# A change to a kernel

A Trainium2 kernel in raw Bass. Each change is traced through the code before it is run; then its result is given, and at the end why.

## The inputs

From the reference program:

~~~python
kernel_name = 'mk_vit_tower_cls_d1_tok_img256_r4_5b6f8b'
~~~

The reference program's inputs, by name, type and shape:

~~~text
x: float32 [64, 1, 112, 112]
cls_tok: float32 [1, 1, 64]
L0_tok_W: float32 [7, 64]
L0_tok_b: float32 [64]
L0_attn_qkv_w: float32 [192, 64]
L0_attn_qkv_b: float32 [192]
L0_attn_proj_w: float32 [64, 64]
L0_attn_proj_b: float32 [64]
L0_attn_logit_scale: float32 [8]
L0_attn_mlp1_w: float32 [96, 2]
L0_attn_mlp1_b: float32 [96]
L0_attn_mlp2_w: float32 [8, 96]
L0_attn_mlp2_b: float32 [8]
L0_ffn_Wq_pk: float32 [64, 512]
L0_ffn_pk_keys: float32 [2, 64, 8, 32]
L0_ffn_Wq: float32 [64, 512]
L0_ffn_keys_table: float32 [32768, 64]
L0_ffn_values_table: float32 [32768, 64]
L0_ffn_Wo: float32 [512, 64]
~~~

## The kernel

This version passes the check below. Parts that the changes do not touch are left out, as marked.

~~~python
from contextlib import ExitStack
import numpy as np
import concourse.bass as bass
from concourse import mybir
F32 = mybir.dt.float32
F32R = mybir.dt.float32r
ALU = mybir.AluOpType
ACT = mybir.ActivationFunctionType
AX = mybir.AxisListType
B, IMG, C = 64, 112, 64
GRID = 8
L = GRID * GRID + 1
H, HD = 8, 8
META = 96
NK, DK, TOPK = 64, 32, 16
NB = 8
T = NB * L
ITERS = B // NB
HALF = T // 2
TT, NT = T // 5, 5
CH = NK * NK // 128
UNITS = 2 * CH
SLOTS = UNITS // 2
RING = 6
R0 = 4
R1 = 3
NCAND = R0 * TOPK + (TOPK - R0) * R1
LOWEST = -3.0e38
MASKED = -1.0e30
EXP_CAP = 80.0
ROUNDING = 2.0 ** -20
EPS = 1e-5
SCALE2 = float(C) ** -0.5
ROWS = 24
MAPS, TOK, LN1, QK, VAL, NRM, ATT = ROWS + 2, ROWS + 4, ROWS + 6, ROWS + 17, ROWS + 21, ROWS + 23, ROWS + 32
TASKS, PERIOD = 2 * NB, 6
PROJ = ATT + TASKS * PERIOD + 11
LN2 = PROJ + 4
def shape_constants():
    def resize(n):
        scale = n / GRID
        x = (np.arange(GRID) + 0.5) * scale - 0.5
        w = np.maximum(0.0, 1.0 - np.abs(x[:, None] - np.arange(n)[None, :]) / scale)
        return w / w.sum(axis=1, keepdims=True)
    def haar(n):
# ... lines 46 to 71 left out
def build(nc, d):
    with ExitStack() as ctx:
        def sb(name, shape, dt=F32):
            return ctx.enter_context(nc.sbuf_tensor(name, shape, dt))
        pass_sems = []
        def bsem(name):
            s = ctx.enter_context(nc.semaphore(name))
            pass_sems.append(s)
            return s
# ... lines 81 to 85 left out
        std_ready, inv_ready, inv_mm, ln_ready = (
            bsem("std_ready"), bsem("inv_ready"), bsem("inv_mm"), bsem("ln_ready"))
# ... lines 88 to 100 left out
            bsem("sc_mm"), bsem("sc_out"), bsem("shift_ready"), bsem("z_ready"), bsem("rz_ready"),
            bsem("st_mm"), bsem("hi_ready"), bsem("st_ready"))
        pool_link, best_ready, cand_ready, top_ready, sc_shifted = (
            bsem("pool_link"), bsem("best_ready"), bsem("cand_ready"), bsem("top_ready"), bsem("sc_shifted"))
        a_ready, e_ready, w_ready, out_done, kv_ready = (
            bsem("a_ready"), bsem("e_ready"), bsem("w_ready"), bsem("out_done"), bsem("kv_ready"))
        q2_mm, q2_out, s2_mm, s2_add, s2_red, s2_sub, s2_exp, s2_sum, s2_inv, p2_ready = (
            bsem("q2_mm"), bsem("q2_out"), bsem("s2_mm"), bsem("s2_add"), bsem("s2_red"), bsem("s2_sub"),
            bsem("s2_exp"), bsem("s2_sum"), bsem("s2_inv"), bsem("p2_ready"))
        pt2_mm, pt2_out, v2_mm, v2_out, o2_mm, o2_out, ffn_mm, ffn_added = (
            bsem("pt2_mm"), bsem("pt2_out"), bsem("v2_mm"), bsem("v2_out"), bsem("o2_mm"), bsem("o2_out"),
            bsem("ffn_mm"), bsem("ffn_added"))
        attend_sems = pass_sems[pass_sems.index(s2_mm):]
        y_mm, y_out, y_stored = bsem("y_mm"), bsem("y_out"), bsem("y_stored")
        h_moved = bsem("h_moved")
        def sem(name):
            return ctx.enter_context(nc.semaphore(name))
        consts_in, spread_in = sem("consts_in"), sem("spread_in")
        tables_in = [sem(f"table{h}_in") for h in range(H)]
        set_mm, set_act, set_dve, set_pool = sem("set_mm"), sem("set_act"), sem("set_dve"), sem("set_pool")
        pass_end, pass_clear = sem("pass_end"), sem("pass_clear")
        table = sb("table", [128, H, CH, 128])
        spread = sb("spread", [128, CH * 128], F32R)
        spread_f = table[:, H - 1, :, :].rearrange("p c n -> p (c n)")
        ident = sb("ident", [128, 128])
        filters = sb("filters", [IMG, 32])
        w_tok = sb("w_tok", [128, GRID, C])
# ... lines 128 to 135 left out
        mlp2 = sb("mlp2", [META + 1, H])
        pos_bias = sb("pos_bias", [L, H, L])
        causal = sb("causal", [L, L])
        pk_q, pk_k = (table[0:DK, H - 2, 0:8, :].rearrange("p c n -> p (c n)").rearrange("p (g n) -> p g n", g=16),
                      table[0:DK, H - 2, 8:16, :].rearrange("p c n -> p (c n)").rearrange("p (g n) -> p g n", g=16))
        w_sim = sb("w_sim", [C, H, 2 * NK])
        w_q2, w_o2 = sb("w_q2", [C, H * C]), sb("w_o2", [C, H, C])
        eps, mean = sb("eps", [128, 1]), sb("mean", [C, 1])
        h_sb, xh = sb("h_sb", [C, T]), sb("xh", [C, T])
        wts = sb("wts", [128, RING, HALF])
        kv = sb("kv", [128, T])
        rz_row = sb("rz_row", [128, 2, T])
        st_hi, st_lo = sb("st_hi", [128, 2, T], F32R), sb("st_lo", [128, 2, T], F32R)
        q2, s2, pt2 = sb("q2", [C, T]), sb("s2", [128, T]), sb("pt2", [L, T])
        o2, v2 = q2, s2[0:L, 0:NB * C].rearrange("p (b c) -> p b c", b=NB)
        y_sb = s2[0:TT, 0:NT * C]
        sc = sb("sc", [TT, 4, 2 * NK])
        best = sb("best", [TT, 2, 2, TOPK])
        rest = sb("rest", [TT, 2, NK])
        cand, cand_rest = sb("cand", [TT, NCAND]), sb("cand_rest", [TT, NCAND])
        top = sb("top", [TT, 4, 24])
# ... lines 157 to 160 left out
        xf, hf = hx[0:C, :], hx[C:128, :]
# ... lines 162 to 165 left out
        image = scratch_v[0:IMG, 0:NB * IMG].rearrange("p (b x) -> p b x", b=NB)
        sq = scratch_v[:, 0:T]
        inv = scratch_v[0:L, 0:NB * 128].rearrange("p (b c) -> p b c", b=NB)
        expo, pt = scratch[0:L, 0:2, :], scratch[0:L, 2:4, :]
        hid, rel, mlp1 = (wts[0:META + 1, 0, 0:2 * L - 1], wts[0:3, 1, 0:2 * L - 1],
                          wts[0:3, 2, 0:META])
        kx_t = sb("kx", [128, 2, HALF])
        kx = kx_t[0:C, :, :].rearrange("p a (h m) -> p a h m", h=H // 2)
        rows, maps = kx_t[0:IMG, 0, 0:NB * 32], kx_t[:, 1, 0:NB * GRID]
        nrm_t = sb("nrm", [L, 2 * C])
        nrm, o_tok = (nrm_t[:, :].rearrange("p (b h) -> p b h", b=NB),
                      nrm_t[:, :].rearrange("p (a c) -> p a c", a=2))
        std = sb("std", [L, NB])
        red = sb("red", [L, 2, 2, H // 2])
        ps = ctx.enter_context(nc.psum_tensor("ps", [128, 8, 512], F32))
        NA, FR, ACC, TK, AT = 3, 3, 4, 5, 6
        def bank(stage, kind):
            return {"scores": 0, "weights": FR, "output": 1, "turned": 2}[stage] if kind == "first" else FR
        def pair(parts):
            return ps[0:parts, AT:AT + 2, 0:HALF]
        def halves(ap):
            return ap.rearrange("p (s t) -> p s t", s=2)
        def half(ap, s):
            return ap[:, s * HALF:(s + 1) * HALF]
        x_v = d["x"].rearrange("b c y x -> y (b c) x")
        out_v = d["out"].rearrange("(i j) n c -> i (j n) c", j=NB).rearrange("i (t p) c -> i p t c", p=TT)
        consts = [(ident[:, :], "ident"), (filters[:, :], "filters"), (tok_b, "tok_b"), (cls_tok, "cls_tok"),
                  (center, "center"), (head_of[:, :], "head_of"), (w_qk[:, :], "w_qk"), (b_qk[:, :], "b_qk"),
                  (w_v, "w_v"), (b_v[:, :], "b_v"), (w_proj[:, :], "w_proj"), (b_proj, "b_proj"),
                  (q_scale[:, :], "q_scale"), (rel, "rel"), (mlp1, "mlp1"), (mlp2[:, :], "mlp2"),
                  (causal[:, :], "causal"), (w_q2[:, :], "w_q2"),
                  (w_tok[:, :, :].rearrange("p j c -> p (j c)"), "w_tok"),
                  (w_o2[:, :, :].rearrange("p h c -> p (h c)"), "w_o2"), (pk_q, "pk_q"), (pk_k, "pk_k")]
        def tile_at(u, step):
            t = (u - step) // 4
            return t if (u - step) % 4 == 0 and 0 <= t < NT else None
        def task_at(q, step):
            j = (q - ATT - step) // PERIOD
            return j if (q - ATT - step) % PERIOD == 0 and 0 <= j < TASKS else None
        def slots(kind):
            for hh in range(H + (kind == "last")):
                for u in range(SLOTS):
                    ahead = hh < H and (hh == H - 1 if kind == "first" else kind == "middle" or hh < H - 1)
                    yield (hh, u, hh * SLOTS + u, kind != "first" and hh < H, kind != "last", ahead,
                           kind != "first")
        def first_tile(kind, hh):
            return 0 if kind == "first" else NT * hh
        block = ctx.enter_context(nc.Block())
        @block.sync
        def _(sp):
            sp.dma_start(image, x_v[:, 0:NB, :]).then_inc(image_in, 16)
            for tile, name in consts:
                sp.dma_start(tile, d[name]).then_inc(consts_in, 16)
            sp.dma_start(spread_f, d["spread"]).then_inc(spread_in, 16)
            for h in range(H - 2):
                sp.dma_start(table[:, h, :, :].rearrange("p c n -> p (c n)"), d["table"][:, h, :])\
                  .then_inc(tables_in[h], 16)
            sp.wait_ge(consts_in, 16 * len(consts))
            sp.wait_ge(spread_in, 16)
            sp.wait_ge(set_mm, 2)
            sp.wait_ge(set_dve, 2)
            for h in range(H - 2, H):
                sp.dma_start(table[:, h, :, :].rearrange("p c n -> p (c n)"), d["table"][:, h, :])\
                  .then_inc(tables_in[h], 16)
            sp.drain().then_inc(pass_end, 1)
            sp.wait_ge(pass_clear, 1)
            with sp.Fori(0, ITERS - 1) as it:
                sp.dma_start(image, x_v[:, bass.ds(it * NB + NB, NB), :]).then_inc(image_in, 16)
                sp.wait_ge(y_out, 1)
                sp.dma_start(out_v[bass.ds(it, 1), :, :, :].rearrange("i p t c -> (i p) t c"),
                             y_sb.rearrange("p (t c) -> p t c", t=NT)).then_inc(y_stored, 16)
                sp.wait_ge(y_stored, 16)
                sp.drain().then_inc(pass_end, 1)
                sp.wait_ge(pass_clear, it + 2)
                sp.nop(nofuse=True)
            for k, block_id in enumerate([ITERS - 1, 0]):
                sp.wait_ge(y_out, k + 1)
                sp.dma_start(out_v[block_id, :, :, :], y_sb.rearrange("p (t c) -> p t c", t=NT))\
                    .then_inc(y_stored, 16)
                sp.wait_ge(y_stored, 16 * (k + 1))
        @block.gpsimd
        def _(pool):
            P = nc.gpsimd
            P.memset(eps[:, :], EPS).then_inc(set_pool, 1)
            P.memset(mean[:, :], 1.0 / C).then_inc(set_pool, 1)
            P.memset(kv[:, :], 0.0).then_inc(set_pool, 1)
            P.memset(q2[:, :], 0.0).then_inc(set_pool, 1)
            P.memset(h_sb[:, :], 0.0).then_inc(set_pool, 1)
            pool.wait_ge(set_pool, 5)
            pool.wait_ge(consts_in, 16 * len(consts))
            def front(q, kind):
                for s in range(2):
                    if q == NRM + 4 + s:
                        pool.wait_ge(nrm_inv, 1)
                        P.tensor_copy(inv[:, 4 * s:4 * s + 4, :].rearrange("p b (h d) -> p b h d", d=HD),
                                      nrm[:, 4 * s:4 * s + 4, :].unsqueeze(3).to_broadcast([L, 4, 2 * H, HD]))\
                            .then_inc(nrm_spread, 1)
                j = task_at(q, -2)
                if j is not None:
                    b, s = j // 2, j % 2
                    pool.wait_ge(qk_unit, 4)
                    if j >= 2:
                        pool.wait_ge(s_mm, j - 1)
                    P.tensor_tensor(kx[:, j % 2, :, :],
                                    xf[:, b * L:(b + 1) * L].unsqueeze(1).to_broadcast([C, H // 2, L]),
                                    head_of[0:C, 4 * s:4 * s + 4].unsqueeze(2)
                                    .to_broadcast([C, H // 2, L]), ALU.mult).then_inc(kx_ready, 1)
                j = task_at(q, 3)
                if j is not None:
                    pool.wait_ge(s_red, j + 1)
                    e = expo[:, j % 2, :].rearrange("p (h m) -> p h m", h=H // 2)
                    P.tensor_tensor(e, e, red[:, j % 2, 0, :].unsqueeze(2).to_broadcast([L, H // 2, L]),
                                    ALU.subtract).then_inc(s_sub, 1)
# ... lines 279 to 305 left out
            def attend(hh, u):
                s = s2[0:L, :].rearrange("p (b m) -> p b m", b=NB)
                if u == 5:
                    pool.wait_ge(s2_red, hh + 1)
                    P.tensor_tensor(s, s, red2[:, 0, :].unsqueeze(2).to_broadcast([L, NB, L]), ALU.subtract)\
                        .then_inc(s2_sub, 1)
                if u == 10:
                    pool.wait_ge(s2_inv, hh + 1)
                    P.tensor_tensor(s, s, red2[:, 1, :].unsqueeze(2).to_broadcast([L, NB, L]), ALU.mult)\
                        .then_inc(p2_ready, 1)
            def run(kind):
                for hh, u, q, dense, front_on, ahead, behind in slots(kind):
                    n0 = first_tile(kind, hh)
                    if ahead and tile_at(u, 4) is not None:
                        candidates(n0 + tile_at(u, 4))
                    if ahead and tile_at(u, 10) is not None:
                        threshold(n0 + tile_at(u, 10))
                    if behind:
                        attend(hh, u)
                    if front_on:
                        front(q, kind)
                    if kind != "last" and hh == H - 1 and u == 0:
                        pool.wait_ge(ln_ready, 4)
                        for s in front_sems:
                            pool.sem_clear(s)
                    if kind == "middle" and hh == H - 1 and u == 30:
                        pool.wait_ge(q2_out, H)
                        for s in attend_sems:
                            pool.sem_clear(s)
            def clear():
                early = front_sems + attend_sems
                for s in pass_sems:
                    if s not in early:
                        pool.sem_clear(s)
                pool.nop().then_inc(pass_clear, 1)
            run("first")
            pool.wait_ge(pass_end, 4)
            pool.nop(nofuse=True)
            clear()
            with pool.Fori(0, ITERS - 1) as it:
                run("middle")
                pool.wait_ge(pass_end, it * 4 + 8)
                pool.nop(nofuse=True)
                clear()
            run("last")
        @block.tensor
        def _(pe):
            mm = nc.tensor.matmul
            tr = nc.tensor.transpose
            pe.wait_ge(consts_in, 16 * len(consts))
            mm(ps[0:META, 0, 0:2 * L - 1], mlp1, rel, start=True, stop=True).then_inc(set_mm, 1)
            for g in range(2 * H):
                last = mm(ps[0:C, 2 + g // 8, (g % 8) * NK:(g % 8 + 1) * NK], pk_q[:, g, :], pk_k[:, g, :],
                          start=True, stop=True)
            last.then_inc(set_mm, 1)
            pe.wait_ge(set_act, 1)
            pe.wait_ge(set_dve, 1)
            for m in range(L):
                last = mm(ps[0:L, 4 + m // NK, (m % NK) * H:(m % NK + 1) * H], hid[:, L - 1 - m:2 * L - 1 - m],
                          mlp2[:, :], start=True, stop=True)
            last.then_inc(set_mm, 1)
            pe.wait_ge(set_act, 4)
            pe.wait_ge(set_pool, 5)
            def layernorm(q, n, start):
                for s in range(2):
                    if q == start + 2 * s:
                        if s == 1:
                            pe.wait_ge(cen_out, 2 * n + 1)
                        elif n == 0:
                            pe.wait_ge(h1_ready, 1)
                            pe.wait_ge(cls_set, 1)
                        else:
                            pe.wait_ge(h2_ready, 2)
                        mm(ps[0:C, FR, 0:HALF], center, half(hf, s), start=True, stop=True).then_inc(cen_mm, 1)
                    if q == start + 7 + 2 * s:
                        if s == 0:
                            pe.wait_ge(inv_ready, n + 1)
                        else:
                            pe.wait_ge(ln_ready, 2 * n + 1)
                        for b in range(4):
                            last = tr(ps[0:C, FR, b * L:(b + 1) * L],
                                      std[:, 4 * s + b:4 * s + b + 1].to_broadcast([L, C]), ident[0:L, 0:L])
                        last.then_inc(inv_mm, 1)
                if q == start + 4:
                    pe.wait_ge(sq_ready, 2 * n + 2)
                    pe.wait_ge(cen_out, 2 * n + 2)
                    for b in range(NB):
                        last = mm(ps[0:L, FR, b:b + 1], sq[0:C, b * L:(b + 1) * L], mean[:, :],
                                  start=True, stop=True)
                    last.then_inc(var_mm, 1)
# ... lines 396 to 490 left out
                        pe.wait_ge(ot_out, NB)
                        if s == 1:
                            pe.wait_ge(h2_ready, 1)
                        mm(ps[C:128, FR, 0:HALF], w_proj[:, :], half(xf, s), start=True, stop=True)\
                            .then_inc(proj_mm, 1)
                layernorm(q, 1, LN2)
            def scores(n, h, t):
                if n >= 1:
                    pe.wait_ge(sc_out, n)
                if n % NT >= 4 or n >= NT:
                    pe.wait_ge(st_ready, n - n % NT + max(0, n % NT - 3))
                if h == H:
                    pe.wait_ge(ln_ready, 4)
                src = xf if h == H else xh
                mm(ps[0:TT, TK, 0:128], src[:, t * TT:(t + 1) * TT], w_sim[:, h % H, :],
                   start=True, stop=True).then_inc(sc_mm, 1)
            def turn_scores(n):
                pe.wait_ge(sc_shifted, n + 1)
                pe.wait_ge(rz_ready, n + 1)
                pe.wait_ge(sc_out, n - n % NT + min(n % NT + 4, NT))
# ... lines 511 to 515 left out
            def spread_scores(g):
                if g >= H * UNITS:
                    return
                h, w = g // UNITS, g % UNITS
                s, c = w // CH, w % CH
                if w == 0 and h > 0:
                    pe.wait_ge(st_ready, NT * h)
                if g >= NA:
                    pe.wait_ge(w_ready, g - NA + 1)
                k = spread[:, c * 128:(c + 1) * 128]
                o = ps[0:128, g % NA, 0:HALF]
                mm(o, k, half(st_hi[:, h % 2, :], s), start=True, stop=False)
                mm(o, k, half(st_lo[:, h % 2, :], s), start=False, stop=True).then_inc(a_ready, 1)
            def add_rows(g):
                h, c = g // UNITS, g % CH
                pe.wait_ge(w_ready, g + 1)
                if g % UNITS == 0:
                    pe.wait_ge(tables_in[h], 16)
                if c == 0 and g > 0:
                    pe.wait_ge(kv_ready, g // CH)
                mm(ps[0:128, ACC, 0:HALF], table[:, h, c, :], wts[:, g % RING, :],
                   start=(c == 0), stop=(c == CH - 1)).then_inc(out_done, 1)
            def attend(hh, u):
                if u == 2:
                    if hh > 0:
                        pe.wait_ge(q2_out, hh)
                        pe.wait_ge(kv_ready, 2 * hh)
                    for b in range(NB):
                        last = mm(ps[0:L, AT + b // 4, (b % 4) * L:(b % 4 + 1) * L], q2[:, b * L:(b + 1) * L],
                                  kv[0:C, b * L:(b + 1) * L], start=True, stop=True)
                    last.then_inc(s2_mm, 1)
                if u == 12:
                    pe.wait_ge(p2_ready, hh + 1)
                    for b in range(NB):
                        last = tr(ps[0:L, AT + b // 4, (b % 4) * L:(b % 4 + 1) * L],
                                  s2[0:L, b * L:(b + 1) * L], ident[0:L, 0:L])
                    last.then_inc(pt2_mm, 1)
                if u == 14:
                    pe.wait_ge(pt2_out, hh + 1)
                    for b in range(NB):
                        last = tr(ps[0:L, AT, b * C:(b + 1) * C], kv[C:128, b * L:(b + 1) * L],
                                  ident[C:128, C:128])
                    last.then_inc(v2_mm, 1)
                if u == 16:
                    pe.wait_ge(v2_out, hh + 1)
                    for b in range(NB):
                        last = mm(ps[0:C, AT + b // 4, (b % 4) * L:(b % 4 + 1) * L], v2[:, b, :],
                                  pt2[:, b * L:(b + 1) * L], start=True, stop=True)
                    last.then_inc(o2_mm, 1)
                if u == 18:
                    pe.wait_ge(o2_out, hh + 1)
                    for s in range(2):
                        last = mm(ps[0:C, AT + s, 0:HALF], w_o2[:, (hh - 1) % H, :], half(o2, s),
                                  start=True, stop=True)
                    last.then_inc(ffn_mm, 1)
                if u == 20 and hh % H == 0:
                    pe.wait_ge(ffn_added, hh + 1)
                    for t in range(NT):
                        last = tr(ps[0:TT, AT, t * C:(t + 1) * C], h_sb[:, t * TT:(t + 1) * TT], ident[0:C, 0:C])
                    last.then_inc(y_mm, 1)
                if u == 28 and hh < H:
                    pe.wait_ge(ffn_added, hh + 1)
                    pe.wait_ge(y_out, 1)
                    for s in range(2):
                        last = mm(ps[0:C, AT + s, 0:HALF], w_q2[:, hh * C:(hh + 1) * C], half(xh, s),
                                  start=True, stop=True)
                    last.then_inc(q2_mm, 1)
            def run(kind):
                if kind != "first":
                    spread_scores(0)
                    spread_scores(1)
                for hh, u, q, dense, front_on, ahead, behind in slots(kind):
                    n0 = first_tile(kind, hh)
                    if dense:
                        spread_scores(2 * q + 2)
                        if q > 0:
                            add_rows(2 * q - 1)
                    if ahead and tile_at(u, 0) is not None:
                        scores(n0 + tile_at(u, 0), hh + 1, tile_at(u, 0))
                    if ahead and tile_at(u, 13) is not None:
                        turn_scores(n0 + tile_at(u, 13))
                    if behind:
                        attend(hh, u)
                    if front_on:
                        front(q, kind)
                    if dense:
                        spread_scores(2 * q + 3)
                        add_rows(2 * q)
                    if dense and q == H * SLOTS - 1:
                        add_rows(2 * q + 1)
            run("first")
            pe.drain().then_inc(pass_end, 1)
# ... lines 608 to 614 left out
        def _(act):
            A = nc.scalar.activation
            act.wait_ge(set_mm, 1)
            A(hid[0:META, :], ps[0:META, 0, 0:2 * L - 1], ACT.Relu).then_inc(set_act, 1)
            act.wait_ge(set_mm, 2)
            A(w_sim[:, :, :].rearrange("p h n -> p (h n)"),
              ps[0:C, 2:4, :].rearrange("p a n -> p (a n)"), ACT.Copy).then_inc(set_act, 1)
            act.wait_ge(set_mm, 3)
            A(pos_bias[:, :, 0:NK], ps[0:L, 4, :].rearrange("p (m h) -> p h m", h=H), ACT.Copy)\
                .then_inc(set_act, 1)
            A(pos_bias[:, :, NK:L], ps[0:L, 5, 0:H].rearrange("p (m h) -> p h m", h=H), ACT.Copy)\
                .then_inc(set_act, 1)
            act.wait_ge(set_dve, 3)
            A(q_scale[:, :], q_scale[:, :], ACT.Exp).then_inc(set_act, 1)
            act.wait_ge(set_pool, 1)
            def layernorm(q, n, start):
                for s in range(2):
                    if q == start + 2 * s:
                        act.wait_ge(cen_mm, 2 * n + s + 1)
                        A(half(sq[0:C, :], s), ps[0:C, FR, 0:HALF], ACT.Square).then_inc(sq_ready, 1)
                if q == start + 4:
                    act.wait_ge(var_mm, n + 1)
                    A(std[:, :], ps[0:L, FR, 0:NB], ACT.Sqrt, bias=eps[0:L, 0:1]).then_inc(std_ready, 1)
            def front(q, kind):
                if q == ROWS:
                    act.wait_ge(rows_mm, 1)
                    A(rows, ps[0:IMG, FR, 0:NB * 32], ACT.Copy).then_inc(rows_out, 1)
                if q == MAPS:
                    act.wait_ge(maps_mm, 1)
                    A(maps, ps[0:128, FR, 0:NB * GRID], ACT.Copy).then_inc(maps_out, 1)
                if q == TOK:
                    act.wait_ge(tok_mm, 1)
                    act.wait_ge(cls_set, 1)
                if TOK <= q < TOK + 2:
                    h_tok = hf.rearrange("p (b n) -> p b n", b=NB)[:, :, 1:L]\
                        .rearrange("p b (i j) -> p j b i", j=GRID)
                    tok = ps[C:128, FR, :].rearrange("p (j b i) -> p j b i", j=GRID, b=NB)
                    for j in range(4 * (q - TOK), 4 * (q - TOK) + 4):
                        last = A(h_tok[:, j, :, :], tok[:, j, :, :], ACT.Identity, bias=tok_b)
                    if q == TOK + 1:
                        last.then_inc(h1_ready, 1)
                layernorm(q, 0, LN1)
                for s in range(2):
                    if q == QK + 2 * s:
                        act.wait_ge(qk_mm, s + 1)
                        A(half(qk[:, :], s), ps[0:128, FR, 0:HALF], ACT.Identity, bias=b_qk[:, 0:1])\
                            .then_inc(qk_out, 1)
                    if q == QK + 2 * s + 1:
                        act.wait_ge(qk_out, s + 1)
                        A(half(sq, s), half(qk[:, :], s), ACT.Square).then_inc(qk_sq, 1)
                if q == NRM:
                    act.wait_ge(nrm_mm, 1)
                    A(nrm.rearrange("p b h -> p (b h)"), ps[0:L, FR, 0:2 * C], ACT.Sqrt).then_inc(nrm_ready, 1)
                j = task_at(q, 5)
                if j is not None:
                    act.wait_ge(s_sub, j + 1)
                    A(expo[:, j % 2, :], expo[:, j % 2, :], ACT.Exp).then_inc(s_exp, 1)
                j = task_at(q, 8)
                if j is not None:
                    act.wait_ge(pt_mm, j + 1)
                    if j >= 2:
                        act.wait_ge(o_mm, j - 1)
                    A(pt[:, j % 2, :], ps[0:L, bank("weights", kind), 0:HALF], ACT.Copy).then_inc(pt_out, 1)
                j = task_at(q, 15)
                if j is not None and j % 2 == 1:
                    act.wait_ge(ot_mm, j // 2 + 1)
                    A(xf[:, (j // 2) * L:(j // 2 + 1) * L], ps[0:C, bank("turned", kind), 0:L], ACT.Copy).then_inc(ot_out, 1)
                layernorm(q, 1, LN2)
            def scores(n):
                act.wait_ge(sc_mm, n + 1)
                if n >= 4:
                    act.wait_ge(st_mm, n - 3)
                A(sc[:, n % 4, :], ps[0:TT, TK, 0:128], ACT.Copy).then_inc(sc_out, 1)
            def partition_sum(n):
                act.wait_ge(shift_ready, n + 1)
# ... lines 690 to 698 left out
            def exp_unit(g):
                act.wait_ge(a_ready, g + 1)
                if g >= RING:
                    act.wait_ge(out_done, g - RING + 1)
                A(wts[:, g % RING, :], ps[0:128, g % NA, 0:HALF], ACT.Exp).then_inc(e_ready, 1)
            def attend(hh, u):
                if u == 7:
                    act.wait_ge(s2_sub, hh + 1)
                    A(s2[0:L, :], s2[0:L, :], ACT.Exp).then_inc(s2_exp, 1)
                if u == 12:
                    act.wait_ge(pt2_mm, hh + 1)
                    A(halves(pt2[:, :]), pair(L), ACT.Copy).then_inc(pt2_out, 1)
                if u == 14:
                    act.wait_ge(v2_mm, hh + 1)
                    A(v2.rearrange("p b c -> p (b c)"), ps[0:L, AT, :], ACT.Copy).then_inc(v2_out, 1)
                if u == 16:
                    act.wait_ge(o2_mm, hh + 1)
                    A(halves(o2[:, :]), pair(C), ACT.Copy).then_inc(o2_out, 1)
                if u == 20 and hh % H == 0:
                    act.wait_ge(y_mm, hh // H + 1)
                    A(y_sb, ps[0:TT, AT, 0:NT * C], ACT.Copy).then_inc(y_out, 1)
                if u == 28 and hh < H:
                    act.wait_ge(q2_mm, hh + 1)
                    A(halves(q2[:, :]), pair(C), ACT.Copy, scale=SCALE2).then_inc(q2_out, 1)
            def run(kind):
                for hh, u, q, dense, front_on, ahead, behind in slots(kind):
                    n0 = first_tile(kind, hh)
                    if dense:
                        exp_unit(2 * q)
                        exp_unit(2 * q + 1)
                    if ahead and tile_at(u, 0) is not None:
                        scores(n0 + tile_at(u, 0))
                    if ahead and tile_at(u, 11) is not None:
                        partition_sum(n0 + tile_at(u, 11))
                    if ahead and tile_at(u, 13) is not None:
                        turned_scores(n0 + tile_at(u, 13), 0 if kind == "first" else hh + 1, tile_at(u, 13))
                    if behind:
                        attend(hh, u)
                    if front_on:
                        front(q, kind)
            run("first")
            act.drain().then_inc(pass_end, 1)
            act.wait_ge(pass_clear, 1)
            with act.Fori(0, ITERS - 1) as it:
                run("middle")
                act.drain().then_inc(pass_end, 1)
                act.wait_ge(pass_clear, it + 2)
            run("last")
        @block.vector
        def _(dve):
            V = nc.vector
            dve.wait_ge(consts_in, 16 * len(consts))
            V.memset(hid[META:META + 1, :], 1.0).then_inc(set_dve, 1)
            dve.wait_ge(spread_in, 16)
            V.tensor_copy(spread[:, :], spread_f).then_inc(set_dve, 1)
            V.tensor_scalar(q_scale[:, :], q_scale[:, :], float(np.log(1.0 / 0.01)), None, ALU.min)\
                .then_inc(set_dve, 1)
            dve.wait_ge(set_act, 5)
            def layernorm(q, n, start):
                for s in range(2):
                    if q == start + 2 * s + 1:
                        dve.wait_ge(sq_ready, 2 * n + s + 1)
                        V.tensor_copy(half(xf, s), ps[0:C, FR, 0:HALF]).then_inc(cen_out, 1)
                    if q == start + 8 + 2 * s:
                        dve.wait_ge(inv_mm, 2 * n + s + 1)
                        V.tensor_tensor(half(xf, s), ps[0:C, FR, 0:HALF], half(xf, s), ALU.mult)\
                            .then_inc(ln_ready, 1)
                if q == start + 6:
                    dve.wait_ge(std_ready, n + 1)
                    V.reciprocal(std[:, :], std[:, :]).then_inc(inv_ready, 1)
            def front(q, kind):
# ... lines 770 to 824 left out
                for s in range(2):
                    if q == PROJ + 2 * s + 1:
                        dve.wait_ge(proj_mm, s + 1)
                        V.scalar_tensor_tensor(out=half(hf, s), in0=ps[C:128, FR, 0:HALF], scalar=b_proj,
                                               in1=half(hf, s), op0=ALU.add, op1=ALU.add).then_inc(h2_ready, 1)
                layernorm(q, 1, LN2)
            def best16(n, step):
                if step == 1:
                    dve.wait_ge(sc_out, n + 1)
                    if n >= 2:
                        dve.wait_ge(cand_ready, n - 1)
                else:
                    dve.wait_ge(best_ready, 6 * n + 2 * (step - 1))
                for side in range(2):
                    s = sc[:, n % 4, side * NK:(side + 1) * NK]
# ... lines 840 to 874 left out
            def take_sum(k):
                h, s = k // 2, k % 2
                dve.wait_ge(out_done, CH * (k + 1))
                if s == 0:
                    dve.wait_ge(v2_mm, h + 1)
                V.tensor_tensor(half(kv[:, :], s), ps[0:128, ACC, 0:HALF], half(rz_row[:, h % 2, :], s), ALU.mult)\
                    .then_inc(kv_ready, 1)
            def attend(hh, u):
                s = s2[0:L, :].rearrange("p (b m) -> p b m", b=NB)
                if u == 3:
                    dve.wait_ge(s2_mm, hh + 1)
                    if hh == 1:
                        dve.wait_ge(y_stored, 16)
                    for k in range(2):
                        last = V.tensor_tensor(
                            s[:, 4 * k:4 * k + 4, :], ps[0:L, AT + k, 0:HALF].rearrange("p (b m) -> p b m", b=4),
                            causal[:, :].unsqueeze(1).to_broadcast([L, 4, L]), ALU.add)
                    last.then_inc(s2_add, 1)
                if u == 4:
                    dve.wait_ge(s2_add, hh + 1)
                    V.tensor_reduce(red2[:, 0, :], s, AX.X, ALU.max).then_inc(s2_red, 1)
                if u == 8:
                    dve.wait_ge(s2_exp, hh + 1)
                    V.tensor_reduce(red2[:, 1, :], s, AX.X, ALU.add).then_inc(s2_sum, 1)
                if u == 9:
                    dve.wait_ge(s2_sum, hh + 1)
                    V.reciprocal(red2[:, 1, :], red2[:, 1, :]).then_inc(s2_inv, 1)
                if u == 19:
                    dve.wait_ge(ffn_mm, hh + 1)
                    if hh == 1:
                        dve.wait_ge(h_moved, 1)
                    V.tensor_tensor(halves(h_sb[:, :]), pair(C), halves(h_sb[:, :]), ALU.add)\
                        .then_inc(ffn_added, 1)
                if u == 21 and hh == 0:
                    dve.wait_ge(y_mm, 1)
                    V.tensor_copy(h_sb[:, :], hf).then_inc(h_moved, 1)
            def run(kind):
                for hh, u, q, dense, front_on, ahead, behind in slots(kind):
                    n0 = first_tile(kind, hh)
                    g = 2 * q
                    if dense:
                        mask_unit(g)
                    if behind and hh <= H and g > 0 and g % CH == 0 and g <= H * UNITS:
                        take_sum(g // CH - 1)
                    if dense:
                        mask_unit(g + 1)
                    if ahead:
                        h = 0 if kind == "first" else hh + 1
                        if tile_at(u, 14) is not None:
                            low_part(n0 + tile_at(u, 14), h, tile_at(u, 14))
                        if tile_at(u, 12) is not None:
                            invert_sum(n0 + tile_at(u, 12))
                        for step in reversed(range(5)):
                            if tile_at(u, 5 + step) is not None:
                                top24(n0 + tile_at(u, 5 + step), step)
                        for step in (1, 2, 3):
                            if tile_at(u, step) is not None:
                                best16(n0 + tile_at(u, step), step)
                    if behind:
                        attend(hh, u)
                    if front_on:
                        front(q, kind)
                    if kind != "last" and hh == H - 1 and u == 30:
                        dve.wait_ge(ln_ready, 4)
                        if kind == "middle":
                            dve.wait_ge(q2_mm, H)
                        V.tensor_copy(xh[:, :], xf)
                if kind == "middle":
                    take_sum(2 * H - 1)
            run("first")
            dve.drain().then_inc(pass_end, 1)
            dve.wait_ge(pass_clear, 1)
            with dve.Fori(0, ITERS - 1) as it:
# ... lines 948 to 951 left out
def kernel(x, cls_tok, L0_tok_W, L0_tok_b, L0_attn_qkv_w, L0_attn_qkv_b, L0_attn_proj_w, L0_attn_proj_b,
# ... lines 953 to 983 left out
    for name, v in f.items():
        v = np.ascontiguousarray(v)
        arrays[f"in_{name}"] = v
        dram[name] = nc.dram_tensor(f"in_{name}", v.shape, mybir.dt.from_np(v.dtype), kind="ExternalInput").ap()
    dram["out"] = nc.dram_tensor("out", (B, L, C), F32, kind="ExternalOutput").ap()
# ... lines 989 to 992 left out
~~~

## The check

Each version is built for the chip and then run in the instruction-level simulator with its race detector on. The run must end, and the outputs must be finite and agree with the reference within bounds. A version can fail by a data race, a semaphore race, a deadlock, NaN or inf, wrong values, a read of memory that it has not written, or a refusal by the build. The simulator fills memory that was never written with NaN and refuses most reads of bytes that still belong to an earlier tile.

## Change 1, to the kernel above

~~~diff
--- before.py
+++ after.py
@@ -36,6 +36,8 @@
 TASKS, PERIOD = 2 * NB, 6
 PROJ = ATT + TASKS * PERIOD + 11
 LN2 = PROJ + 4
+GROUPS = CH * H // 4
+FOLD = ROWS
 def shape_constants():
     def resize(n):
         scale = n / GRID
@@ -104,12 +106,11 @@
             bsem("pool_link"), bsem("best_ready"), bsem("cand_ready"), bsem("top_ready"), bsem("sc_shifted"))
         a_ready, e_ready, w_ready, out_done, kv_ready = (
             bsem("a_ready"), bsem("e_ready"), bsem("w_ready"), bsem("out_done"), bsem("kv_ready"))
-        q2_mm, q2_out, s2_mm, s2_add, s2_red, s2_sub, s2_exp, s2_sum, s2_inv, p2_ready = (
-            bsem("q2_mm"), bsem("q2_out"), bsem("s2_mm"), bsem("s2_add"), bsem("s2_red"), bsem("s2_sub"),
+        xh_ready, s2_mm, s2_add, s2_red, s2_sub, s2_exp, s2_sum, s2_inv, p2_ready = (
+            bsem("xh_ready"), bsem("s2_mm"), bsem("s2_add"), bsem("s2_red"), bsem("s2_sub"),
             bsem("s2_exp"), bsem("s2_sum"), bsem("s2_inv"), bsem("p2_ready"))
-        pt2_mm, pt2_out, v2_mm, v2_out, o2_mm, o2_out, ffn_mm, ffn_added = (
-            bsem("pt2_mm"), bsem("pt2_out"), bsem("v2_mm"), bsem("v2_out"), bsem("o2_mm"), bsem("o2_out"),
-            bsem("ffn_mm"), bsem("ffn_added"))
+        pt2_mm, pt2_out, v2_mm, v2_out, o2_mm, ffn_added = (
+            bsem("pt2_mm"), bsem("pt2_out"), bsem("v2_mm"), bsem("v2_out"), bsem("o2_mm"), bsem("ffn_added"))
         attend_sems = pass_sems[pass_sems.index(s2_mm):]
         y_mm, y_out, y_stored = bsem("y_mm"), bsem("y_out"), bsem("y_stored")
         h_moved = bsem("h_moved")
@@ -118,6 +119,8 @@
         consts_in, spread_in = sem("consts_in"), sem("spread_in")
         tables_in = [sem(f"table{h}_in") for h in range(H)]
         set_mm, set_act, set_dve, set_pool = sem("set_mm"), sem("set_act"), sem("set_dve"), sem("set_pool")
+        fold_turned, fold_copied, fold_mm, fold_out = (
+            sem("fold_turned"), sem("fold_copied"), sem("fold_mm"), sem("fold_out"))
         pass_end, pass_clear = sem("pass_end"), sem("pass_clear")
         table = sb("table", [128, H, CH, 128])
         spread = sb("spread", [128, CH * 128], F32R)
@@ -139,15 +142,15 @@
         pk_q, pk_k = (table[0:DK, H - 2, 0:8, :].rearrange("p c n -> p (c n)").rearrange("p (g n) -> p g n", g=16),
                       table[0:DK, H - 2, 8:16, :].rearrange("p c n -> p (c n)").rearrange("p (g n) -> p g n", g=16))
         w_sim = sb("w_sim", [C, H, 2 * NK])
-        w_q2, w_o2 = sb("w_q2", [C, H * C]), sb("w_o2", [C, H, C])
+        w_q2, w_fold = sb("w_q2", [C, H * C]), sb("w_fold", [128, H, 128])
         eps, mean = sb("eps", [128, 1]), sb("mean", [C, 1])
         h_sb, xh = sb("h_sb", [C, T]), sb("xh", [C, T])
         wts = sb("wts", [128, RING, HALF])
         kv = sb("kv", [128, T])
         rz_row = sb("rz_row", [128, 2, T])
         st_hi, st_lo = sb("st_hi", [128, 2, T], F32R), sb("st_lo", [128, 2, T], F32R)
-        q2, s2, pt2 = sb("q2", [C, T]), sb("s2", [128, T]), sb("pt2", [L, T])
-        o2, v2 = q2, s2[0:L, 0:NB * C].rearrange("p (b c) -> p b c", b=NB)
+        s2, pt2 = sb("s2", [128, T]), sb("pt2", [L, T])
+        v2 = s2[0:L, 0:NB * C].rearrange("p (b c) -> p b c", b=NB)
         y_sb = s2[0:TT, 0:NT * C]
         sc = sb("sc", [TT, 4, 2 * NK])
         best = sb("best", [TT, 2, 2, TOPK])
@@ -169,6 +172,7 @@
         expo, pt = scratch[0:L, 0:2, :], scratch[0:L, 2:4, :]
         hid, rel, mlp1 = (wts[0:META + 1, 0, 0:2 * L - 1], wts[0:3, 1, 0:2 * L - 1],
                           wts[0:3, 2, 0:META])
+        turned_keys = wts[:, :, :].rearrange("p r t -> p (r t)")[:, 0:1024].rearrange("p (k c n) -> p k c n", k=2, c=4)
         kx_t = sb("kx", [128, 2, HALF])
         kx = kx_t[0:C, :, :].rearrange("p a (h m) -> p a h m", h=H // 2)
         rows, maps = kx_t[0:IMG, 0, 0:NB * 32], kx_t[:, 1, 0:NB * GRID]
@@ -195,7 +199,7 @@
                   (q_scale[:, :], "q_scale"), (rel, "rel"), (mlp1, "mlp1"), (mlp2[:, :], "mlp2"),
                   (causal[:, :], "causal"), (w_q2[:, :], "w_q2"),
                   (w_tok[:, :, :].rearrange("p j c -> p (j c)"), "w_tok"),
-                  (w_o2[:, :, :].rearrange("p h c -> p (h c)"), "w_o2"), (pk_q, "pk_q"), (pk_k, "pk_k")]
+                  (w_fold[C:128, :, C:128], "w_o2"), (pk_q, "pk_q"), (pk_k, "pk_k")]
         def tile_at(u, step):
             t = (u - step) // 4
             return t if (u - step) % 4 == 0 and 0 <= t < NT else None
@@ -215,7 +219,8 @@
         def _(sp):
             sp.dma_start(image, x_v[:, 0:NB, :]).then_inc(image_in, 16)
             for tile, name in consts:
-                sp.dma_start(tile, d[name]).then_inc(consts_in, 16)
+                src = d[name].rearrange("p (h c) -> p h c", h=H) if name == "w_o2" else d[name]
+                sp.dma_start(tile, src).then_inc(consts_in, 16)
             sp.dma_start(spread_f, d["spread"]).then_inc(spread_in, 16)
             for h in range(H - 2):
                 sp.dma_start(table[:, h, :, :].rearrange("p c n -> p (c n)"), d["table"][:, h, :])\
@@ -249,9 +254,13 @@
             P.memset(eps[:, :], EPS).then_inc(set_pool, 1)
             P.memset(mean[:, :], 1.0 / C).then_inc(set_pool, 1)
             P.memset(kv[:, :], 0.0).then_inc(set_pool, 1)
-            P.memset(q2[:, :], 0.0).then_inc(set_pool, 1)
+            P.memset(w_fold[0:C, :, C:128], 0.0).then_inc(set_pool, 1)
+            pool.wait_ge(set_pool, 4)
+            P.memset(w_fold[C:128, :, 0:C], 0.0).then_inc(set_pool, 1)
+            pool.wait_ge(set_pool, 5)
+            P.memset(xh[:, :], 0.0).then_inc(set_pool, 1)
             P.memset(h_sb[:, :], 0.0).then_inc(set_pool, 1)
-            pool.wait_ge(set_pool, 5)
+            pool.wait_ge(set_pool, 7)
             pool.wait_ge(consts_in, 16 * len(consts))
             def front(q, kind):
                 for s in range(2):
@@ -329,7 +338,7 @@
                         for s in front_sems:
                             pool.sem_clear(s)
                     if kind == "middle" and hh == H - 1 and u == 30:
-                        pool.wait_ge(q2_out, H)
+                        pool.wait_ge(ffn_added, H)
                         for s in attend_sems:
                             pool.sem_clear(s)
             def clear():
@@ -358,14 +367,18 @@
                 last = mm(ps[0:C, 2 + g // 8, (g % 8) * NK:(g % 8 + 1) * NK], pk_q[:, g, :], pk_k[:, g, :],
                           start=True, stop=True)
             last.then_inc(set_mm, 1)
+            for h in range(H):
+                last = tr(ps[0:C, 1, h * C:(h + 1) * C], w_q2[:, h * C:(h + 1) * C], ident[0:C, 0:C])
+            last.then_inc(set_mm, 1)
             pe.wait_ge(set_act, 1)
             pe.wait_ge(set_dve, 1)
             for m in range(L):
                 last = mm(ps[0:L, 4 + m // NK, (m % NK) * H:(m % NK + 1) * H], hid[:, L - 1 - m:2 * L - 1 - m],
                           mlp2[:, :], start=True, stop=True)
             last.then_inc(set_mm, 1)
-            pe.wait_ge(set_act, 4)
-            pe.wait_ge(set_pool, 5)
+            pe.wait_ge(set_act, 5)
+            pe.wait_ge(set_pool, 7)
+            pe.wait_ge(set_act, 6)
             def layernorm(q, n, start):
                 for s in range(2):
                     if q == start + 2 * s:
@@ -494,6 +507,26 @@
                         mm(ps[C:128, FR, 0:HALF], w_proj[:, :], half(xf, s), start=True, stop=True)\
                             .then_inc(proj_mm, 1)
                 layernorm(q, 1, LN2)
+            def fold(q):
+                g, step = (q - FOLD) // 3, (q - FOLD) % 3
+                if not 0 <= g < GROUPS:
+                    return
+                h, c = g // (CH // 4), 4 * (g % (CH // 4))
+                if step == 0:
+                    pe.wait_ge(tables_in[h], 16)
+                    if g >= 2:
+                        pe.wait_ge(fold_copied, g - 1)
+                    for i in range(4):
+                        last = tr(ps[0:128, AT + g % 2, i * 128:(i + 1) * 128], table[:, h, c + i, :], ident[:, :])
+                    last.then_inc(fold_turned, 1)
+                if step == 2:
+                    pe.wait_ge(fold_copied, g + 1)
+                    if g >= 2:
+                        pe.wait_ge(fold_out, g - 1)
+                    for i in range(4):
+                        last = mm(ps[0:128, ACC + g % 2, i * 128:(i + 1) * 128], turned_keys[:, g % 2, i, :],
+                                  w_fold[:, h, :], start=True, stop=True)
+                    last.then_inc(fold_mm, 1)
             def scores(n, h, t):
                 if n >= 1:
                     pe.wait_ge(sc_out, n)
@@ -501,7 +534,10 @@
                     pe.wait_ge(st_ready, n - n % NT + max(0, n % NT - 3))
                 if h == H:
                     pe.wait_ge(ln_ready, 4)
-                src = xf if h == H else xh
+                    pe.wait_ge(fold_out, GROUPS)
+                if h == 2 and t == 0:
+                    pe.wait_ge(xh_ready, 1)
+                src = xf if h == H or h == 1 else xh
                 mm(ps[0:TT, TK, 0:128], src[:, t * TT:(t + 1) * TT], w_sim[:, h % H, :],
                    start=True, stop=True).then_inc(sc_mm, 1)
             def turn_scores(n):
@@ -538,10 +574,13 @@
             def attend(hh, u):
                 if u == 2:
                     if hh > 0:
-                        pe.wait_ge(q2_out, hh)
+                        pe.wait_ge(ffn_added, hh)
                         pe.wait_ge(kv_ready, 2 * hh)
+                    if hh == 1:
+                        pe.wait_ge(y_out, 1)
+                        pe.wait_ge(xh_ready, 1)
                     for b in range(NB):
-                        last = mm(ps[0:L, AT + b // 4, (b % 4) * L:(b % 4 + 1) * L], q2[:, b * L:(b + 1) * L],
+                        last = mm(ps[0:L, AT + b // 4, (b % 4) * L:(b % 4 + 1) * L], xh[:, b * L:(b + 1) * L],
                                   kv[0:C, b * L:(b + 1) * L], start=True, stop=True)
                     last.then_inc(s2_mm, 1)
                 if u == 12:
@@ -562,24 +601,11 @@
                         last = mm(ps[0:C, AT + b // 4, (b % 4) * L:(b % 4 + 1) * L], v2[:, b, :],
                                   pt2[:, b * L:(b + 1) * L], start=True, stop=True)
                     last.then_inc(o2_mm, 1)
-                if u == 18:
-                    pe.wait_ge(o2_out, hh + 1)
-                    for s in range(2):
-                        last = mm(ps[0:C, AT + s, 0:HALF], w_o2[:, (hh - 1) % H, :], half(o2, s),
-                                  start=True, stop=True)
-                    last.then_inc(ffn_mm, 1)
                 if u == 20 and hh % H == 0:
                     pe.wait_ge(ffn_added, hh + 1)
                     for t in range(NT):
                         last = tr(ps[0:TT, AT, t * C:(t + 1) * C], h_sb[:, t * TT:(t + 1) * TT], ident[0:C, 0:C])
                     last.then_inc(y_mm, 1)
-                if u == 28 and hh < H:
-                    pe.wait_ge(ffn_added, hh + 1)
-                    pe.wait_ge(y_out, 1)
-                    for s in range(2):
-                        last = mm(ps[0:C, AT + s, 0:HALF], w_q2[:, hh * C:(hh + 1) * C], half(xh, s),
-                                  start=True, stop=True)
-                    last.then_inc(q2_mm, 1)
             def run(kind):
                 if kind != "first":
                     spread_scores(0)
@@ -598,6 +624,8 @@
                         attend(hh, u)
                     if front_on:
                         front(q, kind)
+                    if kind == "first":
+                        fold(q)
                     if dense:
                         spread_scores(2 * q + 3)
                         add_rows(2 * q)
@@ -620,6 +648,9 @@
             A(w_sim[:, :, :].rearrange("p h n -> p (h n)"),
               ps[0:C, 2:4, :].rearrange("p a n -> p (a n)"), ACT.Copy).then_inc(set_act, 1)
             act.wait_ge(set_mm, 3)
+            A(w_fold[0:C, :, 0:C], ps[0:C, 1, :].rearrange("p (h c) -> p h c", h=H), ACT.Copy, scale=SCALE2)\
+                .then_inc(set_act, 1)
+            act.wait_ge(set_mm, 4)
             A(pos_bias[:, :, 0:NK], ps[0:L, 4, :].rearrange("p (m h) -> p h m", h=H), ACT.Copy)\
                 .then_inc(set_act, 1)
             A(pos_bias[:, :, NK:L], ps[0:L, 5, 0:H].rearrange("p (m h) -> p h m", h=H), ACT.Copy)\
@@ -680,6 +711,14 @@
                     act.wait_ge(ot_mm, j // 2 + 1)
                     A(xf[:, (j // 2) * L:(j // 2 + 1) * L], ps[0:C, bank("turned", kind), 0:L], ACT.Copy).then_inc(ot_out, 1)
                 layernorm(q, 1, LN2)
+            def fold(q):
+                g = (q - FOLD) // 3
+                if (q - FOLD) % 3 == 0 and 0 <= g < GROUPS:
+                    act.wait_ge(fold_turned, g + 1)
+                    if g >= 2:
+                        act.wait_ge(fold_mm, g - 1)
+                    A(turned_keys[:, g % 2, :, :].rearrange("p c n -> p (c n)"), ps[0:128, AT + g % 2, :], ACT.Copy)\
+                        .then_inc(fold_copied, 1)
             def scores(n):
                 act.wait_ge(sc_mm, n + 1)
                 if n >= 4:
@@ -711,15 +750,9 @@
                 if u == 14:
                     act.wait_ge(v2_mm, hh + 1)
                     A(v2.rearrange("p b c -> p (b c)"), ps[0:L, AT, :], ACT.Copy).then_inc(v2_out, 1)
-                if u == 16:
-                    act.wait_ge(o2_mm, hh + 1)
-                    A(halves(o2[:, :]), pair(C), ACT.Copy).then_inc(o2_out, 1)
                 if u == 20 and hh % H == 0:
                     act.wait_ge(y_mm, hh // H + 1)
                     A(y_sb, ps[0:TT, AT, 0:NT * C], ACT.Copy).then_inc(y_out, 1)
-                if u == 28 and hh < H:
-                    act.wait_ge(q2_mm, hh + 1)
-                    A(halves(q2[:, :]), pair(C), ACT.Copy, scale=SCALE2).then_inc(q2_out, 1)
             def run(kind):
                 for hh, u, q, dense, front_on, ahead, behind in slots(kind):
                     n0 = first_tile(kind, hh)
@@ -736,6 +769,8 @@
                         attend(hh, u)
                     if front_on:
                         front(q, kind)
+                    if kind == "first":
+                        fold(q)
             run("first")
             act.drain().then_inc(pass_end, 1)
             act.wait_ge(pass_clear, 1)
@@ -753,7 +788,7 @@
             V.tensor_copy(spread[:, :], spread_f).then_inc(set_dve, 1)
             V.tensor_scalar(q_scale[:, :], q_scale[:, :], float(np.log(1.0 / 0.01)), None, ALU.min)\
                 .then_inc(set_dve, 1)
-            dve.wait_ge(set_act, 5)
+            dve.wait_ge(set_act, 6)
             def layernorm(q, n, start):
                 for s in range(2):
                     if q == start + 2 * s + 1:
@@ -828,6 +863,13 @@
                         V.scalar_tensor_tensor(out=half(hf, s), in0=ps[C:128, FR, 0:HALF], scalar=b_proj,
                                                in1=half(hf, s), op0=ALU.add, op1=ALU.add).then_inc(h2_ready, 1)
                 layernorm(q, 1, LN2)
+            def fold(q):
+                g = (q - FOLD) // 3
+                if (q - FOLD) % 3 == 2 and 0 <= g < GROUPS:
+                    h, c = g // (CH // 4), 4 * (g % (CH // 4))
+                    dve.wait_ge(fold_mm, g + 1)
+                    V.tensor_copy(table[:, h, c:c + 4, :].rearrange("p c n -> p (c n)"), ps[0:128, ACC + g % 2, :])\
+                        .then_inc(fold_out, 1)
             def best16(n, step):
                 if step == 1:
                     dve.wait_ge(sc_out, n + 1)
@@ -899,8 +941,11 @@
                 if u == 9:
                     dve.wait_ge(s2_sum, hh + 1)
                     V.reciprocal(red2[:, 1, :], red2[:, 1, :]).then_inc(s2_inv, 1)
-                if u == 19:
-                    dve.wait_ge(ffn_mm, hh + 1)
+                if u == 4 and hh == 0:
+                    dve.wait_ge(s2_mm, 1)
+                    V.tensor_copy(xh[:, :], xf).then_inc(xh_ready, 1)
+                if u == 17:
+                    dve.wait_ge(o2_mm, hh + 1)
                     if hh == 1:
                         dve.wait_ge(h_moved, 1)
                     V.tensor_tensor(halves(h_sb[:, :]), pair(C), halves(h_sb[:, :]), ALU.add)\
@@ -934,11 +979,8 @@
                         attend(hh, u)
                     if front_on:
                         front(q, kind)
-                    if kind != "last" and hh == H - 1 and u == 30:
-                        dve.wait_ge(ln_ready, 4)
-                        if kind == "middle":
-                            dve.wait_ge(q2_mm, H)
-                        V.tensor_copy(xh[:, :], xf)
+                    if kind == "first":
+                        fold(q)
                 if kind == "middle":
                     take_sum(2 * H - 1)
             run("first")
~~~

### Trace

1. The hunks in order.
 - Constants: `GROUPS = CH * H // 4` is 32*8/4 = 64; `FOLD` is 24.
 - Semaphores: `q2_mm`, `q2_out`, `o2_out`, `ffn_mm` go. `xh_ready` comes (a pass semaphore listed before `s2_mm`), plus four `fold_*` outside the pass set.
 - Buffers: `w_o2` and `q2` go. `w_fold` [128,8,128] comes, and `turned_keys` lies over `wts`.
 - DMA: `w_o2` goes to `w_fold[C:128, :, C:128]`.
 - Pool: two `w_fold` memsets and one of `xh`; `set_pool` ends at 7; the clear waits on `ffn_added`.
 - PE: setup transposes into bank 1; `fold`; `scores` sources; `attend` loses u=18 and u=28.
 - ACT: a `w_fold` copy, `fold`, two blocks removed.
 - DVE: `fold`, the `xh` copy at hh=0 u=4, the add at u=17; the old `xh` copy removed.

2. Setup counts. `set_mm` order is meta 1, pk 2, `w_q2` transposes 3, position 4. ACT waits 1, 2, 3, 4 in that order. `set_act` is hid 1, w_sim 2, w_fold 3, pos 4 and 5, q_scale 6. PE needs hid at 1 and then 5 and 6; DVE needs 6. SP's `set_mm, 2` still means the pk products, because the new increment comes after them. `set_pool` is 4+1+1+1 = 7, and Pool's internal waits on 4 and 5 follow its own increments. The counts agree.

3. Who writes `w_fold` before it is read? Rows 0:64 columns 0:64 come from ACT (set_act 3). Rows 0:64 columns 64:128 and rows 64:128 columns 0:64 come from Pool. The last quadrant is the DMA. PE waits `consts_in`, `set_pool` 7 and `set_act` 6 before `fold`. The four regions are disjoint, so unordered writers do not meet.

4. Is the algebra kept? Old: q = SCALE2 * w_q2_h^T xh, score = q·k. The transpose gives w_fold[d,h,c] = SCALE2 * w_q2[c, h*C+d]. `fold` multiplies `turned_keys` [n,p] as the stationary operand with `w_fold[:, h, :]`; the Trainium skill's tensor engine page gives lhsT.T @ rhs, hence [p,n'] = sum of table[p,n] w_fold[n,n']. The key half becomes w_q2 k, which contracts with `xh`. The value half becomes w_o2^T v, so the `o2` product already is the ffn term. `take_sum` only scales by `rz_row`, a normalisation taken as one value per token; the lines filling it are partly left out. Heads: old attend(hh) used q2 built with w_q2 of hh-1 and `w_o2[:, (hh - 1) % H]`, and kv then holds table hh-1. The indices agree.

5. `fold` trips. g=0: q=24 transposes table[0, c 0..3] into bank 6; ACT at q=24 copies to turned_keys[0]; q=26 multiplies into bank 4; DVE at q=26 writes the table back. g=2: PE waits `fold_copied` 1, ACT waits `fold_mm` 1, PE waits `fold_out` 1, so bank 6, slot 0 and bank 4 are free. g=63: h=7, c=28, bank 7, last step q=24+189+2 = 215 < 256. All 64 groups run. The table write waits `fold_mm`, which follows the transposes reading those rows in PE order; the skill's tensor page states matmuls complete in program order.

6. Does bank 5 collide with `TK`? In the first pass scores begin at hh=7, q=224, with h==H, and `pe.wait_ge(fold_out, GROUPS)` stands there. Setup reads of banks 4 and 5 end at set_act 5. The first-kind front uses banks 0, 1, 2 and 3 in the printed lines; part of front is left out. Closed on what is printed.

7. Does `turned_keys` hit hid, rel or mlp1 too early? It takes 1024 of 1560 floats in `wts`. Its first write follows `fold_turned` 1, itself after all setup matmuls on PE. `wts` is next used in the middle pass, after the barrier.

8. Can fold deadlock the first pass? On each engine `fold(q)` follows `front(q)`. PE step 2 needs ACT's copy two slots earlier; DVE's copy needs PE in the same slot. Nothing in an earlier slot needs a later fold. `tables_in` 6 and 7 need `set_mm` 2 and `set_dve` 2, given in setup.

9. `xh` lifetime. Old value: attend hh=0 (head 7 of the previous block) must read the previous `xh`. PE reads it at u=2, and DVE overwrites at u=4 after `dve.wait_ge(s2_mm, 1)`. In the first middle pass it is the Pool zero memset, and kv is zero also, so scores are finite. New readers: scores h=2 begins at hh=1 u=0 with `xh_ready` 1; attend hh=1 waits too. Scores h=1 runs at hh=0, u=0..16, and reads `xf`.

10. Is `xf` still whole then? LN2 ends near q=177 and no printed line writes `xf` until `cen_out` at q=LN1+1=31. That DVE write waits `sq_ready`, from `cen_mm`, which PE issues after the u=16 scores. The DVE copy at u=4 precedes it on the same in-order engine, whose next instruction does not start until the pipe empties, and DVE's own wait for `s2_sum` at u=9, raised by its reduce at u=8, covers that copy. ACT's write at q>=71 depends on that chain. Hidden front lines are not judged.

11. Removed waits in `attend`. u=18 took `o2_out` with it: DVE now reads banks 6 and 7 directly after `o2_mm` hh+1. The next PE write there is u=20 (`ffn_added` hh+1) or the next u=2 (`ffn_added` hh). After y at hh=0, ACT reads bank 6; hh=1 waits `y_out` 1. For hh=0 the pass barrier orders it. `v2` is overwritten at u=3 after `s2_mm`, later than `o2` on PE. `h_sb`: hh=1 waits `h_moved`.

12. Clears. Pool at hh=7 u=30 waits `ffn_added` 8, which needs `o2_mm` 8, hence PE past every attend wait, ACT past `v2_mm`, DVE past its own including `take_sum(14)` at u=16. No waiter remains. `xh_ready` is cleared after all four `pass_end` increments. The fold semaphores are never cleared, so `fold_out` 64 stays met.

13. Last pass: hh=8, u=2 waits `ffn_added` 8, `kv_ready` 16 (take_sum(15) at hh=8 u=0); u=20 waits 9. The values are reachable, as attend semaphores are not cleared there.

14. Legality and space: the Pool memsets touch SBUF only; ACT and DVE write SBUF from PSUM; matmul outputs stay within one bank. Per partition +4096-2048-2080 bytes, slightly less than before.

15. Weighing: no fault found. The riskiest access is the overwrite of `xh` at hh=0, u=4, closed by `dve.wait_ge(s2_mm, 1)` and by the `xh_ready` waits. The remaining doubt lies in the left-out front lines. The forecast is that it passes.

Verdict before the run: it passes the check (chance of passing: 83 in 100).

### Result

The version passed the check. It also gave the right result on a Trainium2 chip.

## Why change 1 passed

A near version failed with a data race:

~~~text
RaceCondition: Serialization hazard (Pool instruction with Q7 core 4 writing SBUF partitions 64-79 then Pool instruction with Q7 core 0 writing SBUF partitions 64-79): the earlier instruction is Pool instruction #7 and engine Pool is only synchronized with Pool instructions through #4 when the current instruction issues; two Q7 cores both reading, or both writing, the same 16 SBUF partitions at the same time can corrupt data and hang the Pool engine (seen on trn2 hardware). Make the Pool engine wait for the earlier instruction's completion before it issues the current one.
Earlier instruction:
[cut]
~~~

From that version to this one:

~~~diff
--- before.py
+++ after.py
@@ -256,5 +256,7 @@
             P.memset(kv[:, :], 0.0).then_inc(set_pool, 1)
             P.memset(w_fold[0:C, :, C:128], 0.0).then_inc(set_pool, 1)
+            pool.wait_ge(set_pool, 4)
             P.memset(w_fold[C:128, :, 0:C], 0.0).then_inc(set_pool, 1)
+            pool.wait_ge(set_pool, 5)
             P.memset(xh[:, :], 0.0).then_inc(set_pool, 1)
             P.memset(h_sb[:, :], 0.0).then_inc(set_pool, 1)
@@ -533,4 +535,5 @@
                 if h == H:
                     pe.wait_ge(ln_ready, 4)
+                    pe.wait_ge(fold_out, GROUPS)
                 if h == 2 and t == 0:
                     pe.wait_ge(xh_ready, 1)
~~~

It holds because the Pool memsets that map different Q7 cores to one 16-partition group are separated. The riskiest place is `P.memset(w_fold[C:128, :, 0:C], 0.0)`. Q7 cores are counted from the operand's start partition, so with start 64 core 0 writes partitions 64-79. `P.memset(kv[:, :], 0.0)` starts at 0 and covers 128 partitions, so its core 4 writes partitions 64-79. The buffers differ, yet the partitions are the same.

The line that keeps it right is `pool.wait_ge(set_pool, 4)`: all four earlier memsets, `kv` included, have then finished. The near version lacks it, and its message names core 4, then core 0, on partitions 64-79. The message as shown prints no operands. Pool instructions after the setup memsets wait for `set_pool` 7, so the later one is this `w_fold` memset, the only one of the seven that starts at 64. The earlier one is `kv` or `eps`, which also covers 128 partitions from 0; the wait on 4 covers both. The deciding rule is the message's, and its hazard is real on trn2. The skill's GPSIMD page adds that consecutive Pool instructions are no barrier between cores.

The added `pool.wait_ge(set_pool, 5)` is not shown to be needed: `xh` lies on partitions 0-63, which share no group with 64-127. A version without that wait alone is not run. The third added line, `pe.wait_ge(fold_out, GROUPS)`, does not bear on this message: it orders the scores in bank 5 after the last fold read of that bank, and no version without it alone is run either.

In the kernel before the change every setup memset on Pool starts at partition 0, so each core always met its own partitions.

The trace in hindsight. The forecast was right, but no step reached the deciding point. Steps 2 and 3 came nearest: step 2 only checked that the waits on 4 and 5 can be met, and step 3 compared `w_fold` regions alone, never `kv` against `w_fold` on partitions 64-79. Step 15 therefore named `xh` as riskiest. Loose: step 10's "ACT's write at q>=71" holds as a bound, but only odd tasks write, so the first is q=77. Too strong: step 10's "does not start until the pipe empties"; a Vector instruction that is not held can start earlier, so the order there rests on DVE's wait for `s2_sum` at u=9, which its reduce at u=8, after the copy, raises. Recounted and right: 64 groups, last fold slot 215, LN2's last slot 177, -32 bytes per partition. Steps 4, 6 and 10 rested partly on left-out lines of `front` and the sums; the passing run settles those doubts for the simulator, and the chip run gave the right result.

To carry over. When a change adds a Pool instruction whose operand starts at a nonzero partition, count the Q7 cores from that start and compare partition groups with every earlier Pool instruction not yet waited for, even in other buffers.
